# A change to a kernel

A Trainium2 kernel in raw Bass. Each change is traced through the code before it is run; then its result is given, and at the end why.

## The inputs

From the reference program:

~~~python
kernel_name = 'mk_perceiver_d2_seqx_r4_71cb23'
~~~

The reference program's inputs, by name, type and shape:

~~~text
x: float32 [2, 256, 256]
ctx_512: float32 [2, 4096, 128]
L0_xattn_Wq: float32 [256, 256]
L0_xattn_Wkv: float32 [512, 128]
L0_xattn_Wo: float32 [256, 256]
L0_attn_conv_w: float32 [256, 1, 4]
L0_attn_conv_b: float32 [256]
L0_attn_A: float32 [256, 16]
L0_attn_Bp_w: float32 [16, 256]
L0_attn_Bp_b: float32 [16]
L0_attn_Cp_w: float32 [16, 256]
L0_attn_Cp_b: float32 [16]
L0_attn_D: float32 [256]
L0_attn_gate_w: float32 [256, 256]
L0_attn_gate_b: float32 [256]
L0_attn_out_w: float32 [256, 256]
L0_attn_out_b: float32 [256]
L0_attn_ln_g: float32 [256]
L0_attn_ln_b: float32 [256]
L0_ffn_w_freq_real: float32 [256, 256]
L0_ffn_w_freq_imag: float32 [256, 256]
L0_ffn_bias: float32 [256]
L1_xattn_Wq: float32 [256, 256]
L1_xattn_bq: float32 [256]
L1_xattn_Wk: float32 [128, 256]
L1_xattn_bk: float32 [256]
L1_xattn_Wv: float32 [128, 256]
L1_xattn_bv: float32 [256]
L1_attn_wq: float32 [256, 256]
L1_attn_bq: float32 [256]
L1_attn_wk: float32 [256, 256]
L1_attn_bk: float32 [256]
L1_attn_wv: float32 [256, 256]
L1_attn_bv: float32 [256]
L1_attn_wo: float32 [256, 256]
L1_attn_bo: float32 [256]
L1_ffn_W1: float32 [8, 1024, 256]
L1_ffn_W2: float32 [8, 256, 1024]
L1_ffn_Wr: float32 [8, 256]
~~~

## The kernel

This version passes the check below. Parts that the changes do not touch are left out, as marked.

~~~python
from contextlib import ExitStack
import numpy as np
import concourse.bass as bass
from concourse import mybir
F32 = mybir.dt.float32
F32R = mybir.dt.float32r
U32 = mybir.dt.uint32
ALU = mybir.AluOpType
ACT = mybir.ActivationFunctionType
AX = mybir.AxisListType
P = 128
B, L, D = 2, 256, 256
T = B * L
NT = T // P
QT = L // P
KF = D // P
S, LAT = 4096, 128
H, DH = 16, 16
SCALE = DH ** -0.5
EPS = 1e-5
NST, TAPS = 16, 4
E, F = 8, 1024
# ... lines 23 to 25 left out
GH = 4
NG = B * H // GH
KT = S // P
CK = 1024
NC = S // CK
PK = 512
NPC = B * S // PK
RB = 3 * DH
RS = 2 * RB
VW = GH * (DH + 1)
# ... lines 36 to 43 stand in the diff
    ctx = ExitStack()
    with ctx:
        def sb(name, shape, dt=F32):
            return ctx.enter_context(nc.sbuf_tensor(name, shape, dt))
        def sem(name):
            return ctx.enter_context(nc.semaphore(name))
        ps = ctx.enter_context(nc.psum_tensor("ps", [P, 8, 512], F32))
        k_stack = sb("k_stack", [P, 2, 2, S], F32R)
        qm_stack = sb("qm_stack", [P, 2, 2, 2 * L], F32R)
        qe_stack = sb("qe_stack", [P, 2, 2, 2 * L], F32R)
        k_hi = sb("k_hi", [P, 2, 2, PK], F32R)
        k_lo = sb("k_lo", [P, 2, 2, PK], F32R)
# ... lines 56 to 61 left out
        q_hi = k_stack[:, 1, 0, 0:2 * T].rearrange("p (c t) -> p c t", c=2)
        q_lo = k_stack[:, 1, 0, 2 * T:4 * T].rearrange("p (c t) -> p c t", c=2)
# ... lines 64 to 66 left out
        xnT = sb("xnT", [P, KF, T])
# ... lines 68 to 70 left out
        rstd = sb("rstd", [P, NT])
# ... lines 72 to 92 stand in the diff
        OB, LG, LB, FB, BV1, BV5, BO5, BQ5R = range(len(ROWS))
# ... lines 94 to 105 left out
        probs = carve(PRING, 512)
        o_raw = carve(NG + 1, L)
# ... lines 108 to 113 stand in the diff
        uf = carve(2, KF, D)
        assert off[0] <= 2 * KT * VW + PRING * 512 + (NG + 1) * L
        off[0] = 2 * KT * VW + PRING * 512 + (NG + 1) * L
# ... lines 117 to 163 left out
        oT5 = carve(KF, T)
# ... lines 165 to 186 left out
        iota5, iota6 = iota_t[:, :], iota_t[:, 0:E]
        umask3 = sb("umask3", [HU, H, TOPU])
        umask = sb("umask", [HU, 8])
# ... lines 190 to 197 stand in the diff
            if name not in sems:
                sems[name] = ctx.enter_context(nc.semaphore(name))
            return sems[name]
        block = ctx.enter_context(nc.Block())
        def f32(v):
            return v.bitcast(F32)
        def scaled_rows(v, n):
            return v.unsqueeze(1).to_broadcast([P, n, D])
        @block.sync
        def _(sp):
# ... lines 208 to 273 stand in the diff
                    sp.wait_ge(s("mx_ready"), (g + 1) * UNITS)
                    load_q(qm_stack, "qm_in", g + 2, par)
                    for c in range(NC):
                        sp.wait_ge(s("s_ready"), 2 * KT * g + 2 * (KT // NC) * (c + 1))
                        load_k(g + 2, par, c)
                    load_q(qe_stack, "qe_in", g + 2, par)
                    sp.wait_ge(s("pv_done"), KT * (g + 1) + 2)
                    load_v(g + 2, par)
            for b in range(B):
                if b == 0:
                    sp.wait_ge(s("y2_ready"), 1)
                else:
                    sp.wait_ge(s("oc_ready"), 1)
                sp.dma_start(ctxT, a["ctxT"][:, b * S:(b + 1) * S]).then_inc(s("c4_in"), 16)
                sp.dma_start(ctxN, a["ctx"][b].rearrange("(k p) l -> p k l", p=P)).then_inc(s("c4_in"), 16)
# ... lines 289 to 293 left out
            sp.wait_ge(s("a5_done"), 1)
            for e in range(2):
                load_expert(e, e)
            with sp.Fori(0, E // 2 - 1) as i:
                for par in range(2):
                    sp.wait_ge(s("y_ready"), NT * (2 * i + par + 1) + NT)
                    load_expert(2 * i + par + 2, par)
            sp.wait_ge(s("x_done"), 1)
            sp.dma_start(a["out"].rearrange("(j p) f -> p j f", p=P), X[:, :, :]).then_inc(s("out_done"), 16)
            sp.wait_ge(s("out_done"), 16)
        @block.gpsimd
        def _(pool):
            steps = [0]
            def step(ins):
                steps[0] += 1
                ins.then_inc(s("pool_step"), 1)
                pool.wait_ge(s("pool_step"), steps[0])
# ... lines 311 to 315 left out
            onezero(ident[:, :], [(ALU.is_equal, 0, [[-1, P]], 1)])
# ... lines 317 to 331 stand in the diff
            step(pool.memset(head_ones, 1.0))
            hv = head_ones.rearrange("p (g c) -> p g c", g=4)
            step(pool.affine_select(out=hv, in_=hv, compare_op=ALU.is_equal, fill=0.0, base=-DH,
# ... lines 335 to 346 left out
            onezero(bd5[:, :, :].rearrange("p c (h u) -> p c h u", u=TOPU),
                    [(ALU.is_ge, 0, [[P, KF], [-DH, H], [0, TOPU]], 1),
# ... lines 349 to 357 stand in the diff
                for c in range(KF):
# ... lines 359 to 368 left out
            for k in range(16):
# ... lines 370 to 374 left out
                pool.tensor_tensor(qm5[:, k % 4, :, :], q.unsqueeze(1).to_broadcast([P, 4, P]),
                                   head_mask[:, 4 * (hq % 2):4 * (hq % 2) + 4].unsqueeze(2).to_broadcast([P, 4, P]),
# ... lines 377 to 445 stand in the diff
                        act.wait_ge(s("s_ready"), 2 * KT * g + 2 * st + bk + 1)
                        act.wait_ge(s("pv_done"), KT * g + st + 1)
# ... lines 448 to 458 stand in the diff
                    exp_pass(2 * i + par, par)
            for par in range(2):
# ... lines 461 to 473 stand in the diff
            for c in range(KF):
                act.wait_ge(s("gate_mm"), c + 1)
                act.activation(gate[:, c, :], ps[:, c, :], ACT.Silu, bias=vecs[:, GB, c:c + 1]
                               ).then_inc(s("gate_ready"), 1)
            for n in range(NST):
# ... lines 479 to 481 left out
                act.activation(c_bc[:, n % 2, :], ps[:, 2 + n % 2, :], ACT.Copy).then_inc(s("c_bc_ready"), 1)
# ... lines 483 to 529 left out
        def _(pe):
            def mm(out, lhsT, rhs, start=True, stop=True):
                return pe.matmul(out, lhsT, rhs, start=start, stop=stop, skip_group_check=True)
            pe.sem_inc(s("pv_done"), 2)
            pe.sem_inc(s("y_ready"), NT)
            def transpose_xn(k):
                pe.wait_ge(s("ln_xn"), TURNS[k])
                for c in range(KF):
                    for j in range(NT):
                        ins = pe.transpose(ps[:, 6 + c, j * P:(j + 1) * P], xn[:, j, c * P:(c + 1) * P], ident[:, :])
# ... lines 540 to 553 stand in the diff
                    n = 0
                    for wi, ti in terms[r]:
                        for c in range(KF):
                            ins = mm(ps[:, r, m * D:(m + 1) * D], wf[:, wi, c, m * P:(m + 1) * P], dft[:, ti, c, :],
# ... lines 558 to 563 stand in the diff
                for r in range(2):
                    for c in range(KF):
                        ins = mm(ps[:, 2, m * D:(m + 1) * D], dft[:, 3 + r, c, m * P:(m + 1) * P], uf[:, r, c, :],
# ... lines 567 to 595 stand in the diff
                q0 = (j % 2) * L + qt * P
                for hf in range(2):
                    k0 = c * CK + hf * 512
                    ins = mm(ps[:, 2 * (un % 2) + hf, :], qm_stack[0:RS, par, j // 2, q0:q0 + P],
                             k_stack[0:RS, par, j // 2, k0:k0 + 512])
                ins.then_inc(s("mx_ready"), 1)
            def grp(g, par):
                if isinstance(g, int):
                    return g // 2 + 1
                return loads[0]
            loads = [None]
            def max_turn(g):
                pe.wait_ge(s("nm_ready"), g + 1)
                for c in range(8):
                    ins = mm(ps[0:1, c // 4, (c % 4) * P:(c % 4 + 1) * P], nm_t[:, c:c + 1], ident_r[:, :])
# ... lines 611 to 617 stand in the diff
                    for ab in range(2):
                        ins = mm(ps[:, 4 + bk, ab * L:(ab + 1) * L],
                                 k_stack[0:RS + 1, par, bk, st * P:(st + 1) * P],
                                 qe_stack[0:RS + 1, par, bk, ab * L:(ab + 1) * L])
                    ins.then_inc(s("s_ready"), 1)
            def values(g, par, st):
                if st == 0:
                    pe.wait_ge(s(f"vs_in{par}"), 16 * grp(g, par))
# ... lines 626 to 632 left out
            def units_at(st):
                lo = min(UNITS, (st * UNITS + 27) // 28)
                hi = min(UNITS, ((st + 1) * UNITS + 27) // 28)
                return range(lo, hi)
            def group_pass(g, par, following, load_now, load_next):
                for st in range(KT):
# ... lines 639 to 644 left out
                    if following:
                        loads[0] = load_next
                        for un in units_at(st):
                            max_unit(g + 1, 1 - par, un)
                            if un == UNITS - 1:
# ... lines 650 to 661 stand in the diff
                group_pass(2 * i, 0, True, i + 1, i + 1)
                group_pass(2 * i + 1, 1, True, i + 1, i + 2)
            group_pass(NG - 2, 0, True, NG // 2, NG // 2)
            group_pass(NG - 1, 1, False, NG // 2, NG // 2)
            pe.wait_ge(s("o_evac"), NG + 2)
            pe.wait_ge(s("masks_ready"), 1)
            for g in range(NG):
                if g >= 2:
                    pe.wait_ge(s("o_norm"), g - 1)
                mm(ps[:, g % 2, 0:L], head_ones, o_raw[:, g + 1, :]).then_inc(s("o_sums"), 1)
            pe.wait_ge(s("wo_in"), 16 * GH)
            for j in range(NT):
                b = j // QT
                pe.wait_ge(s("o_norm"), 4 * (b + 1))
                for g in range(4):
                    ins = mm(ps[:, 2 + j // 2, (j % 2) * D:(j % 2 + 1) * D], o_n[:, 4 * b + g, (j % 2) * P:(j % 2 + 1) * P],
# ... lines 678 to 684 stand in the diff
                ins.then_inc(s("gate_mm"), 1)
# ... lines 686 to 691 left out
            def add_states(n):
                for c in range(KF):
                    k = KF * n + c
                    pe.wait_ge(s("hc_ready"), k + 1)
                    mm(ps[:, 4 + c, :], ident[:, :], hc[:, k % 4, :], n == 0, n == NST - 1).then_inc(s("hc_used"), 1)
            for n in range(NST):
                if n >= 2:
                    pe.wait_ge(s("b_used"), n - 1)
                mm(ps[:, n % 2, :], sel_n[:, n:n + 1].to_broadcast([64, P]), bc_hl[:, :]).then_inc(s("b_ready"), 1)
# ... lines 701 to 714 left out
            for j in range(NT):
                for c in range(KF):
                    ins = mm(ps[:, j // 2, (j % 2) * D:(j % 2 + 1) * D], xnT[:, c, j * P:(j + 1) * P], m_dft[:, c, :],
# ... lines 718 to 724 stand in the diff
                ins.then_inc(s("q1_mm"), 1)
# ... lines 726 to 735 left out
            for b in range(B):
# ... lines 737 to 780 left out
                for qt in range(QT):
# ... lines 782 to 798 stand in the diff
            for k in range(16):
# ... lines 800 to 848 left out
                ins.then_inc(s("oT5_mm"), 1)
# ... lines 850 to 860 stand in the diff
            ins.then_inc(s("r_mm"), 1)
            pe.wait_ge(s("r_copied"), 1)
            with pe.Fori(0, E // 2) as i:
# ... lines 864 to 881 left out
        def _(dve):
            steps = [0]
            def step(ins):
# ... lines 885 to 891 stand in the diff
                return ps[:, bank:bank + 2, :].rearrange("p a (b d) -> p (a b) d", d=D)
            def layernorm(k, src, transposed=True):
# ... lines 894 to 909 left out
# ... lines 910 to 917 stand in the diff
                dve.tensor_tensor(q_lo[:, c, :], ps[:, 4 + c, :], f32(q_hi[:, c, :]), ALU.subtract
                                  ).then_inc(s("q_lo_ready"), 1)
            dve.wait_ge(s("m_mm"), 1)
# ... lines 921 to 938 stand in the diff
                    dve.wait_ge(s("mx_ready"), UNITS * g + un + 1)
                    dve.tensor_reduce(mxp[:, 2 * j + qt, c:c + 1],
                                      ps[:, 2 * (un % 2):2 * (un % 2) + 2, :].rearrange("p a b -> p (a b)"),
                                      AX.X, ALU.max).then_inc(s("mx_used"), 1)
                dve.wait_ge(s("mx_used"), UNITS * (g + 1) + 2)
                dve.tensor_reduce(nm_t[:, :], mxp, AX.X, ALU.max, negate=True).then_inc(s("nm_ready"), 1)
# ... lines 945 to 951 stand in the diff
            max_pass(NG - 1, 1)
            for g in range(NG):
# ... lines 954 to 960 left out
            for c in range(KF):
                step(dve.memset(xpad[:, c, :, 0:TAPS - 1], 0.0))
            dve.wait_ge(s("ln_tr"), 2)
# ... lines 964 to 971 stand in the diff
                step(dve.tensor_scalar(cv, xpad[:, c, :, 0:L], conv_w[:, c, 0:1], vecs[:, CB, c:c + 1],
                                       ALU.mult, ALU.add))
                for t in range(1, TAPS):
# ... lines 975 to 1008 left out
            for c in range(KF):
                step(dve.scalar_tensor_tensor(yT[:, c, :], u[:, c, :], vecs[:, DD, c:c + 1], ps[:, 4 + c, :],
# ... lines 1011 to 1017 stand in the diff
            layernorm(2, xn, transposed=False)
            step(dve.tensor_tensor(xn[:, :, :], xn[:, :, :], scaled_rows(rows[:, LG, :], NT), ALU.mult))
            step(dve.tensor_tensor(X[:, :, :], X[:, :, :], scaled_rows(rows[:, LB, :], NT), ALU.add))
# ... lines 1021 to 1036 left out
            for b in range(B):
# ... lines 1038 to 1047 left out
                dve.tensor_tensor(nm4f.unsqueeze(2), qb, mx4[:, :, 5:6], ALU.subtract).then_inc(s("nm4_cols"), 1)
# ... lines 1049 to 1123 left out
            dve.sem_inc(s("a5_done"), 1)
# ... lines 1125 to 1127 left out
            dve.tensor_copy(r6.rearrange("p a b -> p (a b)"), ps[:, 4, 0:NT * E]).then_inc(s("r_copied"), 1)
            dve.wait_ge(s("r_copied"), 1)
            step(dve.tensor_reduce(c6[:, :, 0:1], r6, AX.X, ALU.max))
            dve.tensor_tensor(r6, r6, c6[:, :, 0:1].to_broadcast([P, NT, E]), ALU.subtract).then_inc(s("r_ready"), 1)
# ... lines 1132 to 1159 left out
            dve.wait_ge(s("y_used"), NT * E + NT)
            dve.sem_inc(s("x_done"), 1)
_LAYOUT = {
    "x": ("x", lambda v: v.reshape(T, D)),
    "ctx": ("ctx_512", lambda v: v),
    "ctxT": ("ctx_512", lambda v: v.transpose(2, 0, 1).reshape(LAT, B * S)),
# ... lines 1166 to 1191 stand in the diff
    w = 2 * np.pi * ((k[:, None] * k[None, :]) % D) / D
    c, sn = np.cos(w), np.sin(w)
    return np.stack([c, sn, -sn, c / D, sn / D]).astype(np.float32)
def kernel(**inputs):
# ... lines 1196 to 1198 left out
    arrays, a = {}, {}
    for name, (source, layout) in _LAYOUT.items():
        arrays[f"in_{name}"] = np.ascontiguousarray(layout(np.asarray(inputs[source])))
# ... lines 1202 to 1207 stand in the diff
    a["out"] = nc.dram_tensor("out", (T, D), F32, kind="ExternalOutput").ap()
# ... lines 1209 to 1211 left out
~~~

## The check

Each version is built for the chip and then run in the instruction-level simulator with its race detector on. The run must end, and the outputs must be finite and agree with the reference within bounds. A version can fail by a data race, a semaphore race, a deadlock, NaN or inf, wrong values, a read of memory that it has not written, or a refusal by the build. The simulator fills memory that was never written with NaN and refuses most reads of bytes that still belong to an earlier tile.

## Change 1, to the kernel above

~~~diff
--- before.py
+++ after.py
@@ -36,8 +36,13 @@
 UNITS = 32
 PRING = 4
 TURNS = {0: 1, 1: 2, 3: 3, 4: 4, 5: 5, 6: 6}
-CRED = 16 * 12
+CRED = 16 * 3
+LOADQ, LOADK = 16 * 6, 16 * 3
 VECS = ("L0_attn_conv_b", "L0_attn_D", "L0_attn_gate_b", "L1_xattn_bq", "L1_xattn_bk", "L1_attn_bq", "L1_attn_bk")
+PACK = (("L0_attn_gate_w", D), ("L0_attn_out_w", D), ("L0_attn_Bp_w", NST), ("L0_attn_Cp_w", NST), ("L0_attn_Bp_w", NST),
+        ("L0_attn_Cp_w", NST), ("L1_xattn_Wq", D), ("L1_xattn_Wk", LAT), ("L1_attn_wq", D), ("L1_attn_wk", D),
+        ("L1_attn_wv", D), ("L1_attn_wo", D), ("L1_ffn_Wr", E), ("L0_attn_conv_w", TAPS), ("L0_attn_A", NST))
+AS_IS = ("L1_xattn_Wq", "L0_attn_conv_w", "L0_attn_A")
 ROWS = ("L0_attn_out_b", "L0_attn_ln_g", "L0_attn_ln_b", "L0_ffn_bias", "L1_xattn_bv", "L1_attn_bv", "L1_attn_bo",
         "L1_attn_bq")
 def perceiver(nc, a):
@@ -72,21 +77,22 @@
         w_a = sb("w_a", [P, KF, D])
         w_kv = sb("w_kv", [P, 2 * D])
         w_o = sb("w_o", [P, NG // B, D])
-        w_gate = sb("w_gate", [P, KF, D])
-        w_out = sb("w_out", [P, KF, D])
-        bc_w = sb("bc_w", [P, KF, 64])
+        w_all = sb("w_all", [P, KF, sum(n for _, n in PACK)])
+        col = [0]
+        def packed(*names):
+            n = sum(w for _, w in names)
+            v = w_all[:, :, col[0]:col[0] + n]
+            col[0] += n
+            return v
+        w_gate, w_out, bc_w, w_q1, w_k1 = (packed(*PACK[i:j]) for i, j in ((0, 1), (1, 2), (2, 6), (6, 7), (7, 8)))
+        w5 = [packed(PACK[i]) for i in range(8, 12)]
+        w_r, conv_w, a_log = (packed(PACK[i]) for i in range(12, 15))
         bc_b = sb("bc_b", [64, 1])
-        conv_w = sb("conv_w", [P, KF, TAPS])
         vecs = sb("vecs", [P, len(VECS), KF])
-        a_log = sb("a_log", [P, KF, NST])
         a_dec = sb("a_dec", [P, KF, NST])
         rows = sb("rows", [P, len(ROWS), D])
         m_dft = sb("m_dft", [P, KF, D])
-        w_q1 = sb("w_q1", [P, KF, D])
-        w_k1 = sb("w_k1", [P, KF, LAT])
         w_v1 = sb("w_v1", [P, D])
-        w5 = sb("w5", [P, 4, KF, D])
-        w_r = sb("w_r", [P, KF, E])
         head_mask = sb("head_mask", [P, 8])
         arena = sb("arena", [P, 13568])
         CB, DD, GB, BQ1, BK1, BQ5, BK5 = range(len(VECS))
@@ -108,6 +114,7 @@
         cx = carve(2, PK)
         v_stage = carve(2, NG // B, PK // P, VW)
         mxp = carve(8, NC)
+        k_full = probs.rearrange("p (r k) f -> p r k f", k=2)
         off[0] = 0
         dft = carve(5, KF, D)
         wf = carve(2, KF, D)
@@ -190,8 +197,8 @@
         sel_e = sb("sel_e", [2 * H, B, HU])
         bd5 = sb("bd5", [P, KF, HU])
         bdT5 = sb("bdT5", [HU, D])
-        qd = nc.dram_tensor("q_parts", [NG, 2, GH * DH, L], F32, kind="Internal").ap()
-        kd = nc.dram_tensor("k_parts", [NG, 2, GH * DH, S], F32, kind="Internal").ap()
+        qd = nc.dram_tensor("q_parts", [2, NG, GH * DH, L], F32, kind="Internal").ap()
+        kd = nc.dram_tensor("k_parts", [2, NG, GH * DH, S], F32, kind="Internal").ap()
         vd = nc.dram_tensor("v_parts", [NG, P, KT, VW], F32, kind="Internal").ap()
         sems = {}
         def s(name):
@@ -208,66 +215,77 @@
             for par in range(2):
                 sp.sem_inc(s(f"st_out{par}"), CRED)
             sp.dma_start(X[:, :, :], a["x"].rearrange("(j p) f -> p j f", p=P)).then_inc(s("x_in"), 16)
-            sp.dma_start(w_kv[:, :], a["wkvT"]).then_inc(s("w0_in"), 16)
+            sp.dma_start(w_kv[:, :], a["wkvT"]).then_inc(s("wkv_in"), 16)
             sp.dma_start(w_a[:, :, :], a["wqT"].rearrange("(c p) n -> p c n", p=P)).then_inc(s("w0_in"), 16)
             for n in range(2):
                 sp.dma_start(cx[:, n, :], a["ctxT"][:, n * PK:(n + 1) * PK]).then_inc(s(f"cx_in{n}"), 16)
-            sp.wait_ge(s("q_hi_ready"), KF)
-            sp.wait_ge(s("q_lo_ready"), KF)
-            for g in range(NG):
-                b, c, r = g // 4, (g % 4) // 2, 64 * (g % 2)
-                for i, part in enumerate((q_hi, q_lo)):
-                    sp.dma_start(qd[g, i], f32(part[r:r + 64, c, b * L:(b + 1) * L])).then_inc(s("q_out"), 16)
             def load_ctx(n, par):
                 sp.dma_start(cx[:, par, :], a["ctxT"][:, bass.ds(n * PK, PK)]).then_inc(s(f"cx_in{par}"), 16)
             def store_parts(b, nb, n, par):
-                sp.wait_ge(s("kl_done"), 2 * n + 2 + 4)
-                sp.wait_ge(s("v_done"), 2 * n + 2 + 4)
-                for g in range(4):
-                    for i, part in enumerate((k_hi, k_lo)):
-                        sp.dma_start(kd[b * 4 + g, i, :, bass.ds(nb * PK, PK)],
-                                     f32(part[64 * (g % 2):64 * (g % 2) + 64, par, g // 2, :])
-                                     ).then_inc(s(f"st_out{par}"), 16)
-                for g in range(4):
-                    sp.dma_start(vd[b * 4 + g, :, bass.ds(nb * 4, 4), :],
-                                 v_stage[:, par, g, :, :]).then_inc(s(f"st_out{par}"), 16)
-            for b in range(B):
-                with sp.Fori(0, 4 if b == 0 else 3) as i:
-                    for par in range(2):
-                        n = (i + 4 * b) * 2 + par
-                        sp.wait_ge(s("kv_ready"), 4 * n + 4)
-                        load_ctx(n + 2, par)
-                        store_parts(b, i * 2 + par, n, par)
-            for par in range(2):
-                store_parts(1, 6 + par, NPC - 2 + par, par)
+                sp.wait_ge(s("kl_done"), 2 * n + 2)
+                sp.wait_ge(s("v_done"), 2 * n + 2 + 2)
+                for i, part in enumerate((k_hi, k_lo)):
+                    sp.dma_start(kd[i, 4 * b:4 * b + 4, :, bass.ds(nb * PK, PK)].rearrange(
+                        "(c g) r k -> (g r) c k", g=2), f32(part[:, par, :, :])).then_inc(s(f"st_out{par}"), 16)
+                sp.dma_start(vd[4 * b:4 * b + 4, :, bass.ds(nb * 4, 4), :].rearrange("g p k v -> p g k v"),
+                             v_stage[:, par, :, :, :]).then_inc(s(f"st_out{par}"), 16)
             def load_q(buf, name, g, par):
                 for ab in range(2):
                     for blk, hl in enumerate((0, 0, 1)):
-                        r = ab * RB + blk * DH
-                        src = qd[bass.ds(g, 1), hl].rearrange("g (r a d) q -> d (g r) a q", a=2, d=DH)[:, :, ab, :]
+                        r = blk * 2 * DH + ab * DH
+                        src = qd[hl, bass.ds(g, 1)].rearrange("g (r a d) q -> d (g r) a q", a=2, d=DH)[:, :, ab, :]
                         sp.dma_start(f32(buf[r:r + DH, par, :, ab * L:(ab + 1) * L]), src).then_inc(s(f"{name}{par}"), 16)
             def load_k(g, par, c):
-                for ab in range(2):
-                    for blk, hl in enumerate((0, 1, 0)):
-                        r = ab * RB + blk * DH
-                        src = kd[bass.ds(g, 1), hl, :, c * CK:(c + 1) * CK].rearrange(
-                            "g (r a d) k -> d (g r) a k", a=2, d=DH)[:, :, ab, :]
-                        sp.dma_start(f32(k_stack[r:r + DH, par, :, c * CK:(c + 1) * CK]), src
-                                     ).then_inc(s(f"ks_in{par}{c}"), 16)
+                for blk, hl in enumerate((0, 1, 0)):
+                    src = kd[hl, bass.ds(g, 1), :, c * CK:(c + 1) * CK].rearrange("g (r d) k -> d (g r) k", d=2 * DH)
+                    sp.dma_start(f32(k_stack[blk * 2 * DH:(blk + 1) * 2 * DH, par, :, c * CK:(c + 1) * CK]), src
+                                 ).then_inc(s(f"ks_in{par}{c}"), 16)
             def load_v(g, par):
                 sp.dma_start(v_grp[:, par, :, :], vd[bass.ds(g, 1)].rearrange("g p k v -> p (g k) v")
                              ).then_inc(s(f"vs_in{par}"), 16)
-            sp.wait_ge(s("q_out"), 16 * 2 * NG)
+            def chunk_traffic(b, nb, par, last=False):
+                n = b * NPC // B + nb
+                if not last:
+                    sp.wait_ge(s("kv_ready"), 4 * n + 4)
+                    load_ctx(n + 2, par)
+                store_parts(b, nb, n, par)
+            for i in range(NC):
+                for par in range(2):
+                    chunk_traffic(0, 2 * i + par, par)
+                if i >= 1:
+                    for par in range(2):
+                        sp.wait_ge(s(f"st_out{par}"), 16 * 3 * i + CRED)
+                    load_k(0, 0, i - 1)
+            sp.wait_ge(s("q_hi_ready"), KF)
+            sp.wait_ge(s("q_lo_ready"), KF)
+            for i, part in enumerate((q_hi, q_lo)):
+                for b in range(B):
+                    sp.dma_start(qd[i, 4 * b:4 * b + 4].rearrange("(c g) r q -> (g r) c q", g=2),
+                                 f32(part[:, :, b * L:(b + 1) * L])).then_inc(s("q_out"), 16)
             for par in range(2):
-                sp.wait_ge(s(f"st_out{par}"), 16 * 12 * NPC // 2 + CRED)
+                sp.wait_ge(s(f"st_out{par}"), 16 * 3 * NC + CRED)
+            load_k(0, 0, NC - 1)
+            sp.wait_ge(s("q_out"), 16 * 2 * B)
             sp.wait_ge(s("q_zero"), 2)
+            load_q(qm_stack, "qm_in", 0, 0)
             sp.wait_ge(s("dft_done"), 1)
-            for g in range(2):
-                load_q(qm_stack, "qm_in", g, g)
-                for c in range(NC):
-                    load_k(g, g, c)
-                load_q(qe_stack, "qe_in", g, g)
-                load_v(g, g)
+            for i in range(NC):
+                for par in range(2):
+                    chunk_traffic(1, 2 * i + par, par, last=i == NC - 1)
+                if i == 0:
+                    load_q(qe_stack, "qe_in", 0, 0)
+                    load_v(0, 0)
+                elif i == 1:
+                    load_q(qm_stack, "qm_in", 1, 1)
+                    load_k(1, 1, 0)
+                elif i == 2:
+                    for c in range(1, NC):
+                        load_k(1, 1, c)
+                else:
+                    load_q(qe_stack, "qe_in", 1, 1)
+                    load_v(1, 1)
+            for par in range(2):
+                sp.wait_ge(s(f"st_out{par}"), 16 * 3 * NPC // 2 + CRED)
             with sp.Fori(0, NG // 2 - 1) as i:
                 for par in range(2):
                     g = i * 2 + par
@@ -317,15 +335,15 @@
             step(pool.memset(f32(ident_r[:, :]), 1.0))
             step(pool.affine_select(out=ident_r[:, :], in_=f32(ident_r[:, :]), compare_op=ALU.is_equal, fill=0.0,
                                     base=0, pattern=[[-1, P]], channel_multiplier=1))
-            pool.memset(f32(qm_stack[:, :, :, :]), 0.0).then_inc(s("q_zero"), 1)
-            pool.wait_ge(s("q_zero"), 1)
-            pool.memset(f32(qe_stack[:, :, :, :]), 0.0).then_inc(s("q_zero"), 1)
-            pool.wait_ge(s("q_zero"), 2)
-            step(pool.memset(v_stage, 1.0))
-            pool.memset(f32(k_stack[RS:RS + 1, 0, :, :]), 1.0).then_inc(s("ones_rows"), 1)
-            pool.wait_ge(s("ones_rows"), 1)
-            step(pool.memset(w_o[:, :, :], 0.0))
-            pool.sem_inc(s("pool_ready"), 1)
+            with pool.Fori(0, NPC // 2) as i:
+                for par in range(2):
+                    n = 2 * i + par
+                    for k in range(2):
+                        pool.wait_ge(s("k_copied"), 2 * n + k + 3)
+                        pool.wait_ge(s(f"st_out{par}"), CRED * (i + 1))
+                        pool.tensor_tensor(k_lo[:, par, k, :], k_full[:, par, k, :], f32(k_hi[:, par, k, :]),
+                                           ALU.subtract).then_inc(s("kl_done"), 1)
+            pool.wait_ge(s("wo_zero"), 1)
             for j in range(GH):
                 pool.dma_start(w_o[32 * j:32 * j + DH, :, :],
                                a["woT"].rearrange("(g j d) o -> j d g o", j=GH, d=DH)[j]).then_inc(s("wo_in"), 16)
@@ -349,9 +367,6 @@
                      (ALU.is_ge, DH - 1, [[-P, KF], [DH, H], [0, TOPU]], -1)])
             onezero(bdT5[:, :].rearrange("p (h d) -> p h d", d=DH),
                     [(ALU.is_ge, 0, [[-TOPU, H], [0, DH]], 1), (ALU.is_ge, TOPU - 1, [[TOPU, H], [0, DH]], -1)])
-            pool.wait_ge(s("q_out"), 16 * 2 * NG)
-            pool.memset(f32(k_stack[RS:RS + 1, 1, :, :]), 1.0).then_inc(s("ones_rows"), 1)
-            pool.wait_ge(s("ones_rows"), 2)
             pool.sem_inc(s("masks_ready"), 1)
             k = 0
             for n in range(NST):
@@ -377,69 +392,52 @@
                                    ALU.mult).then_inc(s("qm5_ready"), 1)
         @block.scalar
         def _(act):
-            act.sem_inc(s("v_done"), 4)
+            act.sem_inc(s("v_done"), 2)
+            act.sem_inc(s("k_copied"), 2)
             act.sem_inc(s("p_ready"), 2)
             act.sem_inc(s("o_evac"), 1)
             act.sem_inc(s("hs_ready"), 4)
+            act.dma_start(wf[:, :, :, :], a["freqT"].rearrange("m (c p) n -> p m c n", p=P)).then_inc(s("dft_in"), 16)
             act.dma_start(dft[:, :, :, :], a["dft"].rearrange("m (c p) n -> p m c n", p=P)).then_inc(s("dft_in"), 16)
-            act.dma_start(wf[:, 0, :, :], a["frT"].rearrange("(c p) n -> p c n", p=P)).then_inc(s("dft_in"), 16)
-            act.dma_start(wf[:, 1, :, :], a["fiT"].rearrange("(c p) n -> p c n", p=P)).then_inc(s("dft_in"), 16)
+            act.dma_start(w_all[:, :, :], a["packed"].rearrange("(c p) n -> p c n", p=P)).then_inc(s("w_in"), 16)
+            act.dma_start(w_v1[:, :], a["wv1"]).then_inc(s("w_in"), 16)
+            act.dma_start(bc_b[:, :], a["bc_b"]).then_inc(s("w_in"), 16)
+            act.dma_start(vecs[:, :, :], a["vecs"]).then_inc(s("w_in"), 16)
+            act.dma_start(rows[:, :, :], a["rows"].unsqueeze(0).to_broadcast([P, len(ROWS), D])
+                          ).then_inc(s("w_in"), 16)
             def std(k):
                 act.wait_ge(s("ln_var"), k + 1)
                 act.activation(sd[:, :], mv[:, :, 1], ACT.Sqrt).then_inc(s("ln_sd"), 1)
             def xnT_0(k):
                 act.wait_ge(s("ln_tr"), TURNS[k])
                 act.activation(xnT[:, 0, :], ps[:, 6, :], ACT.Copy).then_inc(s("lnT_a"), 1)
+            def project_out(lo, hi):
+                with act.Fori(lo, hi) as i:
+                    for par in range(2):
+                        n = 2 * i + par
+                        act.wait_ge(s(f"st_out{par}"), CRED * (i + 1))
+                        for k in range(2):
+                            act.wait_ge(s("kv_ready"), 4 * n + k + 1)
+                            act.activation(k_hi[:, par, k, :], ps[:, 4 + k, :], ACT.Copy)
+                            act.activation(k_full[:, par, k, :], ps[:, 4 + k, :], ACT.Copy).then_inc(s("k_copied"), 1)
+                        for k in range(2):
+                            act.wait_ge(s("kv_ready"), 4 * n + k + 3)
+                            for kk in range(2):
+                                dst = v_stage[:, par, :, 2 * k + kk, :].rearrange("p g (j v) -> p g j v", v=DH + 1)
+                                src = ps[:, 6 + k, kk * D:(kk + 1) * D].rearrange("p (g j v) -> p g j v", g=4, j=GH)
+                                ins = act.activation(dst[:, :, :, 0:DH], src, ACT.Copy)
+                            ins.then_inc(s("v_done"), 1)
+            act.wait_ge(s("v_ones"), 1)
+            project_out(0, NPC // 4)
+            act.wait_ge(s("uf_ready"), 1)
+            act.activation(uf[:, :, :, :].rearrange("p a b c -> p (a b c)"),
+                           ps[:, 0:2, :].rearrange("p a b -> p (a b)"), ACT.Copy).then_inc(s("uf_done"), 1)
             std(0)
             xnT_0(0)
-            for name, dst, src in (
-                    ("w2_in", w_gate[:, :, :], a["gateT"].rearrange("(c p) n -> p c n", p=P)),
-                    ("w2_in", w_out[:, :, :], a["outT"].rearrange("(c p) n -> p c n", p=P)),
-                    ("w2_in", bc_w[:, :, 0:16], a["bpT"].rearrange("(c p) n -> p c n", p=P)),
-                    ("w2_in", bc_w[:, :, 16:32], a["cpT"].rearrange("(c p) n -> p c n", p=P)),
-                    ("w2_in", bc_w[:, :, 32:48], a["bpT"].rearrange("(c p) n -> p c n", p=P)),
-                    ("w2_in", bc_w[:, :, 48:64], a["cpT"].rearrange("(c p) n -> p c n", p=P)),
-                    ("w2_in", bc_b[0:16, :], a["bpb"].rearrange("(n o) -> n o", o=1)),
-                    ("w2_in", bc_b[16:32, :], a["cpb"].rearrange("(n o) -> n o", o=1)),
-                    ("w2_in", bc_b[32:48, :], a["bpb"].rearrange("(n o) -> n o", o=1)),
-                    ("w2_in", bc_b[48:64, :], a["cpb"].rearrange("(n o) -> n o", o=1)),
-                    ("w2_in", conv_w[:, :, :], a["conv_w"].rearrange("(c p) k -> p c k", p=P)),
-                    ("w2_in", a_log[:, :, :], a["a_log"].rearrange("(c p) n -> p c n", p=P)),
-                    ("w4_in", w_q1[:, :, :], a["wq1"].rearrange("(c p) n -> p c n", p=P)),
-                    ("w4_in", w_k1[:, :, :], a["wk1T"].rearrange("(c p) n -> p c n", p=P)),
-                    ("w4_in", w_v1[:, :], a["wv1"]),
-                    ("w5_in", w5[:, 0, :, :], a["wq5T"].rearrange("(c p) n -> p c n", p=P)),
-                    ("w5_in", w5[:, 1, :, :], a["wk5T"].rearrange("(c p) n -> p c n", p=P)),
-                    ("w5_in", w5[:, 2, :, :], a["wv5T"].rearrange("(c p) n -> p c n", p=P)),
-                    ("w5_in", w5[:, 3, :, :], a["wo5T"].rearrange("(c p) n -> p c n", p=P)),
-                    ("w6_in", w_r[:, :, :], a["wrT"].rearrange("(c p) n -> p c n", p=P))):
-                act.dma_start(dst, src).then_inc(s(name), 16)
-            act.dma_start(vecs[:, :, :], a["vecs"]).then_inc(s("vec_in"), 16)
-            act.dma_start(rows[:, :, :], a["rows"].unsqueeze(0).to_broadcast([P, len(ROWS), D])
-                          ).then_inc(s("row_in"), 16)
             for c in range(KF):
                 act.wait_ge(s("q_ready"), c + 1)
                 act.activation(q_hi[:, c, :], ps[:, 4 + c, :], ACT.Copy).then_inc(s("q_hi_ready"), 1)
-            act.wait_ge(s("uf_ready"), 1)
-            act.activation(uf[:, :, :, :].rearrange("p a b c -> p (a b c)"),
-                           ps[:, 0:2, :].rearrange("p a b -> p (a b)"), ACT.Copy).then_inc(s("uf_done"), 1)
-            with act.Fori(0, NPC // 2) as i:
-                for par in range(2):
-                    n = 2 * i + par
-                    for k in range(2):
-                        act.wait_ge(s("kv_ready"), 4 * n + k + 1)
-                        act.wait_ge(s(f"st_out{par}"), CRED * (i + 1))
-                        act.activation(k_hi[:, par, k, :], ps[:, 4 * par + k, :], ACT.Copy).then_inc(s("kh_done"), 1)
-                    for k in range(2):
-                        act.wait_ge(s("kv_ready"), 4 * n + k + 3)
-                        if k == 0 and par == 0:
-                            act.wait_ge(s("pool_ready"), 1)
-                        for kk in range(2):
-                            dst = v_stage[:, par, :, 2 * k + kk, :].rearrange("p g (j v) -> p g j v", v=DH + 1)
-                            src = ps[:, 4 * par + 2 + k, kk * D:(kk + 1) * D].rearrange(
-                                "p (g j v) -> p g j v", g=4, j=GH)
-                            ins = act.activation(dst[:, :, :, 0:DH], src, ACT.Copy)
-                        ins.then_inc(s("v_done"), 1)
+            project_out(NPC // 4, NPC // 2)
             def exp_pass(g, par):
                 for st in range(KT):
                     for bk in range(2):
@@ -448,11 +446,10 @@
                         act.activation(probs[:, (2 * st + bk) % PRING, :], ps[:, 4 + bk, :], ACT.Exp,
                                        scale=SCALE).then_inc(s("p_ready"), 1)
                     if st == 2:
-                        if isinstance(g, int) or par == 0:
-                            pass
                         act.wait_ge(s("pv_done"), KT * g + 2)
                         act.activation(o_raw[:, bass.ds(g, 1), :], ps[:, 7 - par, 0:L].unsqueeze(1),
                                        ACT.Copy).then_inc(s("o_evac"), 1)
+            act.wait_ge(s("kl_done"), 2 * NPC)
             act.wait_ge(s("pv_zero"), 1)
             with act.Fori(0, NG // 2 - 1) as i:
                 for par in range(2):
@@ -461,13 +458,12 @@
                 exp_pass(NG - 2 + par, par)
             act.wait_ge(s("pv_done"), KT * NG + 2)
             act.activation(o_raw[:, NG, :], ps[:, 7, 0:L], ACT.Copy).then_inc(s("o_evac"), 1)
-            act.wait_ge(s("w2_in"), 16 * 12)
+            act.wait_ge(s("w_in"), 16 * 5)
             act.activation(a_dec[:, :, :], a_log[:, :, :], ACT.Exp).then_inc(s("act_step"), 1)
             act.wait_ge(s("act_step"), 1)
             act.activation(a_dec[:, :, :], a_dec[:, :, :], ACT.Exp, scale=-1.0).then_inc(s("a_dec_ready"), 1)
             std(1)
             xnT_0(1)
-            act.wait_ge(s("vec_in"), 16)
             for c in range(KF):
                 act.wait_ge(s("conv_ready"), c + 1)
                 act.activation(u[:, c, :], conv[:, c, :], ACT.Silu).then_inc(s("u_ready"), 1)
@@ -540,14 +536,23 @@
                 ins.then_inc(s("ln_tr"), 1)
                 pe.wait_ge(s("lnT_a"), TURNS[k])
                 pe.wait_ge(s("lnT_d"), TURNS[k])
-            pe.wait_ge(s("pool_step"), 2)
-            transpose_xn(0)
-            pe.wait_ge(s("w0_in"), 32)
-            for m in range(KF):
-                for c in range(KF):
-                    ins = mm(ps[:, 4 + m, :], w_a[:, c, m * P:(m + 1) * P], xnT[:, c, :], c == 0, c == KF - 1)
-                ins.then_inc(s("q_ready"), 1)
-            pe.wait_ge(s("dft_in"), 48)
+            def project(par, i):
+                n = 2 * i + par
+                pe.wait_ge(s(f"cx_in{par}"), 16 * (i + 1))
+                for m in range(2):
+                    pe.wait_ge(s("k_copied"), 2 * n + m + 1)
+                    mm(ps[:, 4 + m, :], w_kv[:, m * P:(m + 1) * P], cx[:, par, :]).then_inc(s("kv_ready"), 1)
+                for m in range(2):
+                    pe.wait_ge(s("v_done"), 2 * n + m + 1)
+                    for kk in range(2):
+                        t = 2 * m + kk
+                        ins = mm(ps[:, 6 + m, kk * D:(kk + 1) * D], cx[:, par, t * P:(t + 1) * P], w_kv[:, D:2 * D])
+                    ins.then_inc(s("kv_ready"), 1)
+            pe.wait_ge(s("wkv_in"), 16)
+            with pe.Fori(0, NPC // 4) as i:
+                for par in range(2):
+                    project(par, i)
+            pe.wait_ge(s("dft_in"), 32)
             terms = (((0, 0), (1, 2)), ((0, 1), (1, 0)))
             for r in range(2):
                 for m in range(KF):
@@ -558,6 +563,15 @@
                                      n == 0, n == 3)
                             n += 1
             ins.then_inc(s("uf_ready"), 1)
+            pe.wait_ge(s("pool_step"), 2)
+            pe.wait_ge(s("v_done"), NPC + 2)
+            pe.wait_ge(s("k_copied"), NPC + 2)
+            transpose_xn(0)
+            pe.wait_ge(s("w0_in"), 16)
+            for m in range(KF):
+                for c in range(KF):
+                    ins = mm(ps[:, 4 + m, :], w_a[:, c, m * P:(m + 1) * P], xnT[:, c, :], c == 0, c == KF - 1)
+                ins.then_inc(s("q_ready"), 1)
             pe.wait_ge(s("uf_done"), 1)
             for m in range(KF):
                 n = 0
@@ -567,29 +581,14 @@
                                  n == 0, n == 3)
                         n += 1
             ins.then_inc(s("m_mm"), 1)
-            pe.wait_ge(s("m_ready"), 1)
             pe.wait_ge(s("q_hi_ready"), KF)
             pe.wait_ge(s("q_lo_ready"), KF)
-            with pe.Fori(0, NPC // 2) as i:
-                for par in range(2):
-                    n = 2 * i + par
-                    pe.wait_ge(s(f"cx_in{par}"), 16 * (i + 1))
-                    for m in range(2):
-                        pe.wait_ge(s("kl_done"), 2 * n + m + 1)
-                        mm(ps[:, 4 * par + m, :], w_kv[:, m * P:(m + 1) * P], cx[:, par, :]).then_inc(s("kv_ready"), 1)
-                    for m in range(2):
-                        pe.wait_ge(s("v_done"), 2 * n + m + 1)
-                        for kk in range(2):
-                            t = 2 * m + kk
-                            ins = mm(ps[:, 4 * par + 2 + m, kk * D:(kk + 1) * D], cx[:, par, t * P:(t + 1) * P],
-                                     w_kv[:, D:2 * D])
-                        ins.then_inc(s("kv_ready"), 1)
             def max_unit(g, par, un):
                 c, j, qt = un // 8, (un % 8) // 2, un % 2
                 if un == 0:
-                    pe.wait_ge(s(f"qm_in{par}"), 96 * grp(g, par))
+                    pe.wait_ge(s(f"qm_in{par}"), LOADQ * grp(g, par))
                 if un % 8 == 0:
-                    pe.wait_ge(s(f"ks_in{par}{c}"), 96 * grp(g, par))
+                    pe.wait_ge(s(f"ks_in{par}{c}"), LOADK * grp(g, par))
                 if un == 0 and not (isinstance(g, int) and g == 0):
                     pe.wait_ge(s("nm_row"), g)
                 pe.wait_ge(s("mx_used"), UNITS * g + un + 1)
@@ -611,7 +610,7 @@
                 ins.then_inc(s("nmt_ready"), 1)
             def scores(g, par, st):
                 if st == 0:
-                    pe.wait_ge(s(f"qe_in{par}"), 96 * grp(g, par))
+                    pe.wait_ge(s(f"qe_in{par}"), LOADQ * grp(g, par))
                     pe.wait_ge(s("nm_row"), g + 1)
                 for bk in range(2):
                     pe.wait_ge(s("p_ready"), 2 * KT * g + 2 * st + bk + 1)
@@ -650,12 +649,16 @@
                                 max_turn(g + 1)
                     loads[0] = load_now
                     values(g, par, st)
-            pe.wait_ge(s("kl_done"), 2 * NPC + 4)
-            pe.wait_ge(s("v_done"), 2 * NPC + 4)
+            for n in range(NPC // 2):
+                project(n % 2, (NPC // 2 + n) // 2)
+                if n == 0:
+                    pe.wait_ge(s("m_ready"), 1)
+                for un in range(n * UNITS // (NPC // 2), (n + 1) * UNITS // (NPC // 2)):
+                    max_unit(0, 0, un)
+            pe.wait_ge(s("k_copied"), 2 * NPC + 2)
+            pe.wait_ge(s("v_done"), 2 * NPC + 2)
             pe.wait_ge(s("pv_zero"), 1)
             pe.wait_ge(s("ones_rows"), 2)
-            for un in range(UNITS):
-                max_unit(0, 0, un)
             max_turn(0)
             scores(0, 0, 0)
             with pe.Fori(0, NG // 2 - 1) as i:
@@ -678,7 +681,7 @@
                              w_o[:, g, :], g == 0, g == 3)
             ins.then_inc(s("y1_ready"), 1)
             transpose_xn(1)
-            pe.wait_ge(s("w2_in"), 16 * 12)
+            pe.wait_ge(s("w_in"), 16 * 5)
             for m in range(KF):
                 for c in range(KF):
                     ins = mm(ps[:, m, :], w_gate[:, c, m * P:(m + 1) * P], xnT[:, c, :], c == 0, c == KF - 1)
@@ -718,7 +721,6 @@
                              c == 0, c == KF - 1)
             ins.then_inc(s("y3_ready"), 1)
             transpose_xn(4)
-            pe.wait_ge(s("w4_in"), 48)
             for m in range(KF):
                 for c in range(KF):
                     ins = mm(ps[:, m, :], w_q1[:, c, m * P:(m + 1) * P], xnT[:, c, :], c == 0, c == KF - 1)
@@ -782,17 +784,16 @@
                     ins = mm(ps[:, 2, qt * D:(qt + 1) * D], ocT[:, qt * P:(qt + 1) * P], w_v1[:, :])
                 ins.then_inc(s("y4_ready"), 1)
             transpose_xn(5)
-            pe.wait_ge(s("w5_in"), 64)
             for w in range(2):
                 for m in range(KF):
                     for c in range(KF):
-                        ins = mm(ps[:, 2 * w + m, :], w5[:, w, c, m * P:(m + 1) * P], xnT[:, c, :], c == 0, c == KF - 1)
+                        ins = mm(ps[:, 2 * w + m, :], w5[w][:, c, m * P:(m + 1) * P], xnT[:, c, :], c == 0, c == KF - 1)
                     ins.then_inc(s("qk5_mm"), 1)
             for w in range(2):
                 for j in range(NT):
                     for c in range(KF):
                         ins = mm(ps[:, 4 + 2 * w + j // 2, (j % 2) * D:(j % 2 + 1) * D], xnT[:, c, j * P:(j + 1) * P],
-                                 w5[:, 2 * w, c, :], c == 0, c == KF - 1)
+                                 w5[2 * w][:, c, :], c == 0, c == KF - 1)
                 ins.then_inc(s("qv5_mm"), 1)
             pe.wait_ge(s("k5_ready"), 1)
             pe.wait_ge(s("qv5_ready"), 2)
@@ -850,11 +851,10 @@
             pe.wait_ge(s("oT5_ready"), 1)
             for j in range(NT):
                 for c in range(KF):
-                    ins = mm(ps[:, 2 + j // 2, (j % 2) * D:(j % 2 + 1) * D], oT5[:, c, j * P:(j + 1) * P], w5[:, 3, c, :],
+                    ins = mm(ps[:, 2 + j // 2, (j % 2) * D:(j % 2 + 1) * D], oT5[:, c, j * P:(j + 1) * P], w5[3][:, c, :],
                              c == 0, c == KF - 1)
             ins.then_inc(s("y5_ready"), 1)
             transpose_xn(6)
-            pe.wait_ge(s("w6_in"), 16)
             for j in range(NT):
                 for c in range(KF):
                     ins = mm(ps[:, 4, E * j:E * (j + 1)], xnT[:, c, j * P:(j + 1) * P], w_r[:, c, :], c == 0, c == KF - 1)
@@ -885,7 +885,6 @@
                 steps[0] += 1
                 ins.then_inc(s("dve_step"), 1)
                 dve.wait_ge(s("dve_step"), steps[0])
-            dve.sem_inc(s("kl_done"), 4)
             dve.sem_inc(s("mx_used"), 2)
             dve.sem_inc(s("y_used"), NT)
             def tiles(bank):
@@ -910,8 +909,13 @@
             def xnT_1(k):
                 dve.wait_ge(s("ln_tr"), TURNS[k])
                 dve.tensor_copy(xnT[:, 1, :], ps[:, 7, :]).then_inc(s("lnT_d"), 1)
+            dve.memset(v_stage, 1.0).then_inc(s("v_ones"), 1)
             dve.wait_ge(s("x_in"), 16)
             layernorm(0, X)
+            dve.memset(f32(qm_stack[:, :, :, :]), 0.0).then_inc(s("q_zero"), 1)
+            dve.memset(f32(qe_stack[:, :, :, :]), 0.0).then_inc(s("q_zero"), 1)
+            dve.memset(f32(k_stack[RS:RS + 1, 0, :, :]), 1.0).then_inc(s("ones_rows"), 1)
+            dve.memset(w_o[:, :, :], 0.0).then_inc(s("wo_zero"), 1)
             xnT_1(0)
             for c in range(KF):
                 dve.wait_ge(s("q_hi_ready"), c + 1)
@@ -921,18 +925,6 @@
             dve.tensor_copy(m_dft[:, :, :].rearrange("p a b -> p (a b)"), ps[:, 2, :]).then_inc(s("m_ready"), 1)
             dve.wait_ge(s("m_ready"), 1)
             dve.sem_inc(s("dft_done"), 1)
-            with dve.Fori(0, NPC // 2) as i:
-                for par in range(2):
-                    n = 2 * i + par
-                    for k in range(2):
-                        dve.wait_ge(s("kh_done"), 2 * n + k + 1)
-                        dve.wait_ge(s(f"st_out{par}"), CRED * (i + 1))
-                        dve.tensor_tensor(k_lo[:, par, k, :], ps[:, 4 * par + k, :], f32(k_hi[:, par, k, :]),
-                                          ALU.subtract).then_inc(s("kl_done"), 1)
-            dve.wait_ge(s("kv_ready"), 4 * NPC)
-            dve.wait_ge(s("v_done"), 2 * NPC + 4)
-            dve.wait_ge(s("kl_done"), 2 * NPC + 4)
-            dve.memset(ps[:, 6:8, 0:L], 0.0).then_inc(s("pv_zero"), 1)
             def max_pass(g, par):
                 for un in range(UNITS):
                     c, j, qt = un // 8, (un % 8) // 2, un % 2
@@ -945,7 +937,11 @@
                 dve.wait_ge(s("nmt_ready"), g + 1)
                 dve.tensor_copy(qe_stack[RS:RS + 1, par, :, :], ps[0:1, 0:2, :]).then_inc(s("nm_row"), 1)
             dve.wait_ge(s("q_zero"), 2)
+            dve.wait_ge(s("q_out"), 16 * 2 * B)
+            dve.memset(f32(k_stack[RS:RS + 1, 1, :, :]), 1.0).then_inc(s("ones_rows"), 1)
             max_pass(0, 0)
+            dve.wait_ge(s("v_done"), 2 * NPC + 2)
+            dve.memset(ps[:, 6:8, 0:L], 0.0).then_inc(s("pv_zero"), 1)
             with dve.Fori(0, NG // 2 - 1) as i:
                 for par in range(2):
                     max_pass(2 * i + par + 1, 1 - par)
@@ -964,8 +960,7 @@
             xnT_1(1)
             dve.wait_ge(s("lnT_d"), 2)
             dve.wait_ge(s("lnT_a"), 2)
-            dve.wait_ge(s("w2_in"), 16 * 12)
-            dve.wait_ge(s("vec_in"), 16)
+            dve.wait_ge(s("w_in"), 16 * 5)
             for c in range(KF):
                 step(dve.tensor_copy(xpad[:, c, :, TAPS - 1:], xnT[:, c, :].rearrange("p (b l) -> p b l", b=B)))
                 cv = conv[:, c, :].rearrange("p (b l) -> p b l", b=B)
@@ -1011,7 +1006,6 @@
                                               ALU.mult, ALU.add))
                 ins = dve.tensor_tensor(yT[:, c, :], yT[:, c, :], gate[:, c, :], ALU.mult)
             ins.then_inc(s("yT_ready"), 1)
-            dve.wait_ge(s("row_in"), 16)
             step(dve.tensor_tensor(xn[:, :, :], xn[:, :, :], scaled_rows(rows[:, OB, :], NT), ALU.add))
             dve.wait_ge(s("y2_ready"), 1)
             step(dve.tensor_tensor(xn[:, :, :], xn[:, :, :], tiles(6), ALU.add))
@@ -1166,26 +1160,9 @@
     "wqT": ("L0_xattn_Wq", lambda v: v.T),
     "wkvT": ("L0_xattn_Wkv", lambda v: v.T),
     "woT": ("L0_xattn_Wo", lambda v: v.T),
-    "conv_w": ("L0_attn_conv_w", lambda v: v.reshape(D, TAPS)),
-    "a_log": ("L0_attn_A", lambda v: v),
-    "bpT": ("L0_attn_Bp_w", lambda v: v.T),
-    "bpb": ("L0_attn_Bp_b", lambda v: v),
-    "cpT": ("L0_attn_Cp_w", lambda v: v.T),
-    "cpb": ("L0_attn_Cp_b", lambda v: v),
-    "gateT": ("L0_attn_gate_w", lambda v: v.T),
-    "outT": ("L0_attn_out_w", lambda v: v.T),
-    "frT": ("L0_ffn_w_freq_real", lambda v: v.T),
-    "fiT": ("L0_ffn_w_freq_imag", lambda v: v.T),
-    "wq1": ("L1_xattn_Wq", lambda v: v),
-    "wk1T": ("L1_xattn_Wk", lambda v: v.T),
     "wv1": ("L1_xattn_Wv", lambda v: v),
-    "wq5T": ("L1_attn_wq", lambda v: v.T),
-    "wk5T": ("L1_attn_wk", lambda v: v.T),
-    "wv5T": ("L1_attn_wv", lambda v: v.T),
-    "wo5T": ("L1_attn_wo", lambda v: v.T),
     "w1T": ("L1_ffn_W1", lambda v: v.transpose(0, 2, 1)),
     "w2T": ("L1_ffn_W2", lambda v: v.transpose(0, 2, 1)),
-    "wrT": ("L1_ffn_Wr", lambda v: v.T),
 }
 def dft_tables():
     k = np.arange(D)
@@ -1202,6 +1179,12 @@
     arrays["in_vecs"] = np.ascontiguousarray(
         np.stack([np.asarray(inputs[n]).reshape(KF, P).T for n in VECS], axis=1))
     arrays["in_rows"] = np.stack([np.asarray(inputs[n]) for n in ROWS])
+    arrays["in_packed"] = np.concatenate(
+        [v.reshape(D, n) if name in AS_IS else v.T for name, n, v in
+         ((name, n, np.asarray(inputs[name])) for name, n in PACK)], axis=1)
+    arrays["in_bc_b"] = np.concatenate([np.asarray(inputs["L0_attn_Bp_b"]), np.asarray(inputs["L0_attn_Cp_b"])] * 2
+                                       ).reshape(4 * NST, 1)
+    arrays["in_freqT"] = np.stack([np.asarray(inputs["L0_ffn_w_freq_real"]).T, np.asarray(inputs["L0_ffn_w_freq_imag"]).T])
     arrays["in_dft"] = dft_tables()
     for name, v in arrays.items():
         a[name[3:]] = nc.dram_tensor(name, v.shape, mybir.dt.from_np(v.dtype), kind="ExternalInput").ap()
~~~

### Trace

1. Hunks in order.
 - Constants: CRED becomes 48; LOADQ 96, LOADK 48; PACK lists packed weights.
 - Buffers: `w_all` replaces separate weight tiles. `k_full` is a view of `probs`.
 - DRAM: `qd` and `kd` get the hi/lo axis first.
 - SP: 3 stores per chunk, unrolled chunk traffic, early loads of groups 0 and 1.
 - Pool: the `k_lo` subtraction moves here; the memsets leave.
 - ACT: packed DMAs; `project_out` in two halves around `uf`, LN 0 and `q_hi`.
 - PE: `project` uses banks 4-7 for both parities; 8 chunks come first, and 8 interleave with `max_unit(0, 0, un)` in banks 0-3.
 - DVE: takes the memsets; the `pv_zero` memset moves behind `max_pass(0, 0)`.
 - Waits on `w2_in`, `w4_in`, `w5_in`, `w6_in`, `vec_in` and `row_in` become `w_in` or go away. Host arrays are packed to match.

2. Are the chunk credits right? `k_copied` and `v_done` start at 2. For n=0, PE waits `k_copied` 1 and 2, and ACT raises it to 3 and 4. Pool waits `2 * n + k + 3`, which is 3 and 4. For n=7 Pool waits 17 and 18; for n=15, 33 and 34, which is 2+32. `kl_done` now starts at 0, and the store waits `2 * n + 2`, so 2 for n=0 and 32 for n=15. `v_done` in the store waits 4 for n=0. These agree.

3. Can a store's count be met by a mixture of chunks? `st_out{par}` starts at 48, and each chunk adds 3 × 16. ACT and Pool both wait `CRED * (i + 1)` before they overwrite `k_hi`, `v_stage` and `k_lo`. Chunk n+2's store therefore cannot be issued until chunk n's 48 has arrived. SP's `16 * 3 * i + CRED` before `load_k(0, 0, i - 1)` is 96 at i=1, exactly pair 0 landed. The Trainium skill's DMA page asks for the full increment, and it is taken.

4. Does the row regrouping of the stacks keep the product? K rows are now `blk*32 + a*16 + d`, from `(r d)` with d=32. Q rows are `blk * 2 * DH + ab * DH`, the same order. Parts (0,1,0) against (0,0,1) give hi·hi, lo·hi and hi·lo as before. In the store, `(c g) r k -> (g r) c k` maps group 4b+2c+g to partitions 64g+r, half c, which is the old mapping. Shapes are [128, 2, 512] on both sides. Six Q DMAs give 96, and three K DMAs give 48. Consistent.

5. Do the packed weights have writers before their readers? `w_in` receives five DMAs, and 16 × 5 is awaited by ACT, DVE and PE after turn 1, ahead of every later use of `w_q1`, `w5`, `w_r` and `rows`. PACK order gives gate, out, four 16-wide blocks, q1, k1, four w5, router, conv and A; the slices follow it. `bc_b` is Bp, Cp, Bp, Cp. `w_kv` has its own `wkv_in`.

6. Is `k_full` free when it is used? For chunk n+2 the `st_out` wait implies `kl_done` for chunk n, so Pool has read it. The exponentials reuse `probs` only after `kl_done` reaches 32. What of `uf`? dft, wf and uf take 2560+1024+1024 = 4608 words from offset 0. The reset `2 * KT * VW + PRING * 512 + (NG + 1) * L` suggests that `probs` starts at 4352. That would put uf on words 4352 to 4607, the first 256 words of `k_full[:, 0, 0]`. ACT writes `uf` after `uf_ready`, which PE raises after chunk 7 and `dft_in`. Chunk 7 on ACT waits for chunk 5's stores. Nothing there waits for Pool's read of chunk 6 (`kl_done` 13). On that layout the read and the write are unordered. The carve lines before `probs` are left out, so the offset is inferred rather than shown.

7. Are PSUM banks handed over? After chunk 7, PE waits `v_done` and `k_copied` at `NPC + 2` = 18 before transposing into banks 6 and 7. `transpose_xn` ends on `lnT_a` and `lnT_d`. Then q goes to banks 4 and 5, and `q_hi_ready` and `q_lo_ready` come before project 8. Bank 2 holds `m_dft` until `m_ready`, which is awaited before the first max unit. Banks 0 and 1 are released by `uf_done`. All ordered.

8. Do the first half and the loads make progress? DVE does `v_ones` first, then LN 0, which needs `ln_sd` from ACT; ACT gives it after 8 chunks. Those chunks need only SP, PE, Pool and `v_ones`. SP then waits for q hi/lo, `q_out` and `q_zero`, then `dft_done`; each comes from an engine that is not waiting on SP for it. Chunks 8 and 9 of `cx` were already requested at n=6 and n=7. `q_hi` and `q_lo` lie in `k_stack[:, 1, 0]`; `load_k(1, 1, 0)` and the second ones row both come after `q_out` reaches 64. No hang up to here.

9. What happens around the first maximum? DVE runs, in order: wait `q_out`, ones row 1, `max_pass(0, 0)`, wait `v_done` 34, `dve.memset(ps[:, 6:8, 0:L], 0.0).then_inc(s("pv_zero"), 1)`. Inside `max_pass`, units 0 to 31 each wait `mx_ready`. PE issues them four per chunk: n=0 gives 0-3, n=3 gives 12-15, n=7 gives 28-31. So all 32 reductions finish. `mx_used` reaches 34, and `nm_t` is written with `nm_ready` = 1.

10. The same `max_pass` then executes `dve.wait_ge(s("nmt_ready"), g + 1)`, which is `nmt_ready` ≥ 1. Who raises it? `max_turn(0)` on PE, by `ins.then_inc(s("nmt_ready"), 1)`. Where does PE stand? After its chunk loop it waits `k_copied` 34 and `v_done` 34, both met, then `pe.wait_ge(s("pv_zero"), 1)`, then `ones_rows` 2, and only then `max_turn(0)`.

11. Can `pv_zero` be raised by someone else? The only printed increment is the DVE memset, which now stands after `max_pass(0, 0)`. In the old text that memset stood before `max_pass`. Can `nmt_ready` start above zero? The printed opening `sem_inc` lists of ACT, PE and DVE do not name it. So DVE holds at `nmt_ready` ≥ 1, with `pv_zero` still 0, and PE holds at `pv_zero` ≥ 1, with `nmt_ready` still 0. Both streams are in order, so neither can pass. ACT also stops at `pv_zero` before its exponentials, and SP stops in its loop at `mx_ready`.

12. Weighing. The cycle between `pv_zero` and `nmt_ready` is closed by printed lines and is met on every schedule, after all 16 chunks and the 32 max units. The `uf` over `k_full` conflict would come earlier in the run. It rests on an offset whose lines are left out, and in time Pool's read of chunk 6 probably precedes the `uf` write by several instructions. It is the second candidate. The forecast is a hang, with a data race as the alternative.

Verdict before the run: it deadlocks (chance of passing: 3 in 100).

### Result

The version failed with a data race.

~~~text
RaceCondition: Single-core race (core 0)
WRITE(arena) without proper synchronization with prior op READ(arena) which is Pool instruction #26, but this WRITE is only synchronized with Pool instructions through #24.
Prior Instruction I-523 :  PL TensorTensor wait:S[st_out0]>=R[Pool_tmp_520] out=[dt.float32r@k_lo_set:[[2048, 128], [1, 512]]] in=[dt.float32@arena_set+4352:[[13568, 128], [1, 512]], dt.float32@k_hi_set:[[2048, 128], [1, 512]]] op=AluOpType.subtract  update:S[kl_done]++1
Current Instruction I-824 : ACT Activation wait:S[uf_ready]>=1 out=[dt.float32@arena_set+3584:[[13568, 128], [1, 1024]]] in=[dt.float32@ps_set:[[4096, 128], [1, 1024]], 0, 1, 0] func=ActivationFunctionType.Copy  update:S[uf_done]++1
~~~

## Trying a fix

Step 6 found it: Pool #26, at arena word 4352, is chunk 6's first `k_lo` read; ACT's `uf` write spans 3584 to 4607. ACT needs `kl_done` at 16. Steps 9 to 11 found the hidden deadlock; PE must await `pv_zero` after `max_turn(0)`.

~~~diff
--- before.py
+++ after.py
@@ -431,4 +431,5 @@
             project_out(0, NPC // 4)
             act.wait_ge(s("uf_ready"), 1)
+            act.wait_ge(s("kl_done"), NPC)
             act.activation(uf[:, :, :, :].rearrange("p a b c -> p (a b c)"),
                            ps[:, 0:2, :].rearrange("p a b -> p (a b)"), ACT.Copy).then_inc(s("uf_done"), 1)
@@ -658,7 +659,7 @@
             pe.wait_ge(s("k_copied"), 2 * NPC + 2)
             pe.wait_ge(s("v_done"), 2 * NPC + 2)
-            pe.wait_ge(s("pv_zero"), 1)
             pe.wait_ge(s("ones_rows"), 2)
             max_turn(0)
+            pe.wait_ge(s("pv_zero"), 1)
             scores(0, 0, 0)
             with pe.Fori(0, NG // 2 - 1) as i:
~~~

Eight chunks raise `kl_done` to exactly 16 without needing `uf`, so the new ACT wait can pass. `max_turn(0)` uses only banks 0 and 1; it lets DVE leave `max_pass(0, 0)` and zero banks 6 and 7, still before scores and values. The main risk is another race in left-out lines or in the new load order that the first stop hid. The printed counts otherwise agree, which makes a pass likely. Chance of passing: 82 in 100.

The patched version passed the check.

The run confirms that the two hunks together suffice for the check; neither was run alone, and the patched version was not run on a chip. Both faults are cured. "ACT needs `kl_done` at 16" overstates: 13 covers the one read that shares words with `uf`. The wait gives up overlap of the `uf` copy with Pool's last three subtractions of that half. Placing `k_full` elsewhere in the arena would be another mend.

## Why change 1 failed

The deciding rule comes from the message and code: when two engines touch the same words and at least one writes, a wait or a chain of waits must order them, and neither `uf_ready` nor ACT's earlier waits cover Pool's first read of chunk 6. The Trainium skill's overview page calls unsynchronized access between independent engines a real hazard, so a chip could get wrong `k_lo` values (not run). Before the change `k_lo` was subtracted straight from PSUM, so no live K scratch lay under `uf`.

The second fault's rule: with streams in order, an engine must not wait for a count whose raiser stands behind a wait on that engine's own later increment.

The trace in hindsight. Step 6 reached the exact pair, then step 12 ranked it below the hang: "Pool's read of chunk 6 probably precedes the `uf` write". The race detector judges ordering by waits, so likely timing could not clear it, and `uf` comes long before `max_turn(0)`. Step 6's hedge on the layout was fair, since the reset only suggests where `probs` starts; the message confirms it.

Step 11 errs on SP. Its first loop wait, `(g + 1) * UNITS` at g = 0, is 32, and step 9 itself counts 32 units. SP passes it and would stop at `s_ready` ≥ 16. Step 5 also misplaces ACT's wait on `w_in`: it stands before `std(1)`, not after turn 1, though nothing rests on this.

The `pv_zero` and `nmt_ready` cycle follows from the printed lines, but no run showed it: the race stopped the first, and the patched version has `max_turn(0)` before PE's `pv_zero` wait.

To carry over. When a change puts a temporary in an overlaid arena, compute its word range against every view still live, and require a wait or a chain of waits covering the last use of those words on another engine; rank an unordered pair by where it first occurs, not by likely timing.
